# A change to a kernel

A Trainium2 kernel in raw Bass. Each change is traced through the code before it is run; then its result is given, and at the end why.

## The inputs

The reference program's inputs, by name, type and shape:

~~~text
x: float32 [6250, 512]
src: int32 [100000]
dst: int32 [100000]
L0_gnn_W1: float32 [512, 256]
L0_gnn_b1: float32 [256]
L0_gnn_W2: float32 [256, 512]
L0_gnn_b2: float32 [512]
L0_mix_kqv_w: float32 [512, 1536]
L0_mix_kqv_b: float32 [1536]
L0_mix_proj_w: float32 [512, 512]
L0_mix_proj_b: float32 [512]
L0_mix_n1_g: float32 [512]
L0_mix_n1_b: float32 [512]
L0_mix_n2_g: float32 [512]
L0_mix_n2_b: float32 [512]
L0_mix_mlp_w1: float32 [512, 512]
L0_mix_mlp_b1: float32 [512]
L0_mix_mlp_w2: float32 [512, 512]
L0_mix_mlp_b2: float32 [512]
L0_mix_w: float32 [256, 512]
L0_ffn_fc1_w: float32 [256, 512]
L0_ffn_fc1_b: float32 [256]
L0_ffn_fc2_w: float32 [256, 256]
L0_ffn_fc2_b: float32 [256]
~~~

## The kernel

This version passes the check below. Parts that the changes do not touch are left out, as marked.

~~~python
from contextlib import ExitStack
import numpy as np
import concourse.bass as bass
from concourse import mybir
F32, F32R, F16, BF16, I32 = (mybir.dt.float32, mybir.dt.float32r, mybir.dt.float16, mybir.dt.bfloat16,
                              mybir.dt.int32)
ALU, ACT = mybir.AluOpType, mybir.ActivationFunctionType
N, D, E = 6250, 512, 100000
P, NT = 125, 50
STEPS = NT // 2
HID, M, HL = 256, 256, 256
KC, KH = D // 128, HID // 128
# ... lines 13 to 19 stand in the diff
DST_BITS, SRC_BITS = 13, 13
KEY_BASE, BLANK_TILE = 1024, 60
# ... lines 22 to 27 left out
assert PAIRS % BP == 0 and EDGE_ROWS * EDGE_COLS == E
SORT = [(level, bit) for level in range(1, 18) for bit in reversed(range(level))]
# ... lines 30 to 35 left out
def sort_schedule(per_step):
    at, chunks = PRESORT, []
    while at < len(SORT):
        end = at + 1
        while end < len(SORT) and end - at < per_step and not turned(end):
            end += 1
        chunks.append((at, end))
        at = end
    return chunks
SORT_PARTS = sort_schedule(4)
SORTED = (len(SORT_PARTS) + 1) // 2
assert SORTED <= STEPS - 4
# ... lines 48 to 62 stand in the diff
TURN, SECOND, BETWEEN, THIRD, LAG = pair_counts()
LAST = STEPS + LAG
MORE_SLOTS = STEPS + 3 - LAG
SLOT = [u % 3 if u < MORE_SLOTS else (3 + u - MORE_SLOTS) % 7 for u in range(STEPS)]
USE = [SLOT[:u].count(SLOT[u]) for u in range(STEPS)]
IN_BANKS = STEPS - LAG + 1
EARLY = 2 * (STEPS - 2)
assert MORE_SLOTS >= 4 and IN_BANKS >= 1
# ... lines 71 to 79 left out
def build_program(nc, d):
    ctx = ExitStack()
    with ctx:
# ... lines 83 to 87 left out
        def sem(name):
            counters.append(new_sem(name))
            return counters[-1]
        def ev(name):
            if name not in events:
                events[name] = new_sem("ev_" + name)
            return events[name]
        ACC = sb("acc", NT * RW)
        STEP_WORDS, CONST_WORDS = 12736 + 2 * D, 6600
        EDGE_WORDS, LATE_WORDS, ATT_WORDS, RAW_AT = 2560, 7176, 10240, 10240 - RAW_WORDS
        with ExitStack() as shared:
            WEIGHTS, STEP, CONST = (shared.enter_context(nc.sbuf_tensor("sb_" + name, [128, words], F32)) for name, words in (
# ... lines 100 to 107 left out
        EDGE = WEIGHTS[:, LATE_WORDS:LATE_WORDS + EDGE_WORDS]
        ATT = WEIGHTS[:, LATE_WORDS + EDGE_WORDS:]
        def carver(region):
            at = [0]
            def take(*shape, dt=F32):
                n = int(np.prod(shape))
                words = n if dt in (F32, I32) else (n + 1) // 2
                v = region[:, at[0]:at[0] + words]
                at[0] += (words + 7) // 8 * 8
                assert at[0] <= region.shape[1] + 7, (at[0], region.shape)
                if dt is not F32:
                    v = v.bitcast(dt)
                    if dt is F16:
                        v = v[:, 0:n]
                if len(shape) == 2:
                    v = v.rearrange("p (a b) -> p a b", b=shape[1])
                elif len(shape) == 3:
                    v = v.rearrange("p (a b c) -> p a b c", b=shape[1], c=shape[2])
                return v
            return take
        words_of = lambda v: v.rearrange("p a b -> p (a b)")
        acc = ACC[:, :].rearrange("p (t f) -> p t f", f=RW)
        w1_grams = [W1_PARTS[:, h * UW:(h + 1) * UW] for h in (0, 1)]
        w1_rows = W1_PARTS[:, 2 * UW:2 * UW + 2 * KC * (HID + M)].rearrange("p (h c n) -> p h c n", h=2, c=KC)
# ... lines 132 to 135 left out
        raw_q = ATT[:, RAW_AT:]
        gram_q, fold_q, v_raw = raw_q[:, U_AT:F_AT], by_chunk(raw_q[:, F_AT:V_AT]), by_chunk(raw_q[:, V_AT:])
# ... lines 138 to 144 stand in the diff
        r_bits, up_bits, back_bits = (at_start(HID, dt=I32) for _ in range(3))
        at_start(3440)
        gnn1_raw = at_start(KC, HID)
# ... lines 148 to 156 stand in the diff
        slots = in_groups(2 * RING * RW)
        ring = slots.rearrange("p (s w) -> p s w", w=RW)
        ring_h = slots.bitcast(F16).rearrange("p (s w) -> p s w", w=2 * RW)
        HIGH, LOW_AND_ONE, ONE = slice(0, HID), slice(HID, 2 * HID + 1), slice(2 * HID, 2 * HID + 1)
        late = carver(ATT)
        mlp2_w, gnn2_w, fc1e, fc2_w = late(KC, D), late(KH, D), late(2, HL), late(2, HL)
# ... lines 163 to 175 stand in the diff
        b1_bc, bv_bc, bvp_bc, mb2_bc, b2_bc, fb2_bc = (
            const(HID), const(D), const(D), const(D), const(D), const(HL))
# ... lines 178 to 180 left out
        ones = const(128)
        neg_half, pos_half, neg_one, var4 = const(2), const(2), const(2), const(2, 2)
        eps_c = const(2)
# ... lines 184 to 196 stand in the diff
        s1_ = carver(STEP)
        s1_(2, KC, 2 * P)
# ... lines 199 to 205 left out
        rt, stat_junk, proj_w = s1_(2, HID), s1_(2, D), s1_(KC, D)
# ... lines 207 to 230 left out
        bank = [ctx.enter_context(nc.psum_tensor(f"bank{i}", [128, 512], F32)) for i in range(6)]
        BA, BB, BC, BD, BE, BF = bank
        turn_bank = ctx.enter_context(nc.psum_tensor("turn_bank", [128, COLS], F32))
        BG, BH = turn_bank[:, 0:512], turn_bank[:, 512:1024]
# ... lines 235 to 260 left out
        gathered = [new_sem(f"gathered{k}") for k in range(RING)]
# ... lines 262 to 266 left out
        (h_rows, tr, h_t, feat, feat_c, r_up, r_ok, kadd, hk_mm, qn, qt, qtc,
         y_mm, y_read, zadd, z_ok, m_mm, hits, g_mm, g_add, x_high) = (sem(n) for n in (
# ... lines 269 to 292 left out
        def _(sp):
# ... lines 294 to 302 left out
            sp.dma_start(dst_i[0:P], d["dst"].rearrange("(p j) -> p j", p=P)).then_inc(e_in, 16)
            for c in counters:
                sp.sem_inc(c, 1)
            sp.sem_inc(ev("counters_set"), 1)
            load_xt(passes[0])
# ... lines 308 to 314 stand in the diff
                sp.dma_start(t[:], s, allow_slow_non_contiguous=True).then_inc(rows_in, 16)
            table_v = rows(table)
# ... lines 317 to 329 left out
            def load_x2(t):
                sp.dma_start(x2[t.b][0:P], x_d[:, t.u * 2:t.u * 2 + 2, :]).then_inc(x2_ld[t.b], 16)
            sp.wait_ge(ev("rows_listed"), 1)
# ... lines 333 to 337 left out
            def load_yd(j, s):
                sp.wait_ge(y_st[s], 16 * (j + 1) + 1)
                sp.dma_start(y3[s][0:P], rows(y_d)[:, bass.ds(j * 4 + 2 * s, 2), :]).then_inc(y_ld[s], 16)
# ... lines 341 to 357 left out
            def load_xd(j, s):
                sp.dma_start(x3[0:P, s], x_d[:, bass.ds(j * 4 + 2 * s, 2), :]).then_inc(x3_ld[s], 16)
# ... lines 360 to 413 left out
            for k in range(7):
                sp.wait_ge(o_st[k], 16 * SLOT.count(k) + 1)
        @block.gpsimd
        def _(pool):
            blank = float(np.array((KEY_BASE + BLANK_TILE) << (SRC_BITS + 7) | 127 << DST_BITS, np.int32).view(np.float32))
            def loads(done, pairs):
                for t, s in pairs:
                    pool.dma_start(t, s, allow_slow_non_contiguous=True).then_inc(done, 16)
# ... lines 422 to 440 left out
            def row_scales(t):
                cols = slice(t.u * 2, t.u * 2 + 2)
# ... lines 443 to 448 left out
                pool.tensor_tensor(s12[0:P, cols], var4[0:P, 1], neg_half[0:P, :], ALU.pow).then_inc(scaled, 1)
                pool.wait_ge(scaled, t.u + 2)
            def low_halves(t):
                pool.wait_ge(r_high, t.u + 2)
                high, low = parted_h[t.b][0:P, :, 0:HID], parted_h[t.b][0:P, :, HID:2 * HID]
                pool.tensor_tensor(low, acc[0:P, t.u * 2:t.u * 2 + 2, 0:HID], high, ALU.subtract).then_inc(r_low, 1)
            for t in each_step(1):
# ... lines 456 to 458 left out
                if t.u == SORTED:
                    pool.wait_ge(ev("within"), 1)
                    pool.dma_start(iota_g, d["c_iota_g"]).then_inc(iota_in, 16)
# ... lines 462 to 464 left out
            pool.wait_ge(ev("rows_listed"), 1)
            issued = [0]
            def gathers(end):
                for n in range(issued[0], min(end, PAIRS)):
# ... lines 469 to 475 stand in the diff
                            in_offset=bass.IndirectOffsetOnAxis(ap=row_of[:, n, h:h + 1], axis=0)
                            ).then_inc(gathered[n % RING], 16)
                issued[0] = max(issued[0], min(end, PAIRS))
# ... lines 479 to 482 left out
            for v in range(LAST):
                gathers(TURN + sum(SECOND) + BETWEEN + sum(THIRD[:v]) + RING)
# ... lines 485 to 488 left out
        def _(pe):
# ... lines 490 to 527 left out
            bias_rows(BG, BH, vb_k, wt_k, kqb[:, 0:KC]).then_inc(made("k_grams")[0], 1)
# ... lines 529 to 534 left out
            fold(BE, qt_raw, wt, (0, 1)).then_inc(made("q_folds")[0], 1)
            def q_and_v(u):
                if u == 0:
                    first_grams((BG, BH), qt_raw).then_inc(made("q_grams")[0], 1)
                elif u == 1:
                    pe.wait_ge(*made("q_grams_kept"))
                    last_gram(BG, qt_raw)
                    bias_rows(BG, BH, vb_q, wt, kqb[:, KC:2 * KC]).then_inc(made("q_rest")[0], 1)
# ... lines 543 to 551 left out
            def product(bk, t, m, rhs):
                for c in range(KC):
                    high, low = (v[:, t.b, c, m * P:(m + 1) * P].bitcast(F32R) for v in (xh, xl))
# ... lines 555 to 558 left out
            def gram_product(bk, t, m, grams):
                odd = lambda v: v.rearrange("p (b i) -> p b i", i=128)
                outs = (bk[0:P, :], bk[0:P, 128:128 + M], bk[0:P, 256:256 + M], odd(bk[0:P, :])[:, 1::2, :])
                for c in range(KC):
                    at, n = (0, D) if c == 0 else (D + (c - 1) * M, M)
                    first, second = (v[:, at:at + n].bitcast(F32R) if c < 3 else odd(v[:, at:at + n].bitcast(F32R)) for v in grams)
                    high, low = (v[:, t.b, c, m * P:(m + 1) * P].bitcast(F32R) for v in (xh, xl))
# ... lines 566 to 574 left out
            def k_products(t, m):
# ... lines 576 to 578 left out
                gram_product((BA, BE)[m], t, m, w1_grams).then_inc(k_mm, 1)
# ... lines 580 to 582 left out
            def turn_keys(i):
                pe.wait_ge(sort_ok, sort_ops(i) + 1)
                for b in range(8):
                    mm = pe.transpose(turn_bank[:, b * 128:(b + 1) * 128], keys[i % 2][:, b * 128:(b + 1) * 128], ident[:, :])
                mm.then_inc(sort_tr, 1)
            def turn_for(part):
                if part < len(SORT_PARTS) and turned(SORT_PARTS[part][0]):
                    turn_keys(SORT_PARTS[part][0])
# ... lines 591 to 609 stand in the diff
                    pe.wait_ge(*made("q_folds_kept"))
                k_products(t, 1)
# ... lines 612 to 639 left out
            def q_product(t, m):
# ... lines 641 to 643 left out
                gram_product((BA, BG)[m], t, m, w2_grams).then_inc(k_mm, 1)
# ... lines 645 to 648 left out
            def groups(count):
                for n in range(group_at[0], group_at[0] + count):
# ... lines 651 to 666 stand in the diff
                pe.wait_ge(rows_in, 5 * 16 + 1)
                for c in range(KC):
# ... lines 669 to 672 left out
            def phase2(t, last):
                banks, counts = (BC, BD), spread(SECOND[t.u], 8)
                for m in (0, 1):
# ... lines 676 to 678 left out
                    for c in range(KC):
                        high, low = (v[:, t.b, c, m * P:(m + 1) * P].bitcast(F32R) for v in (xh, xl))
# ... lines 681 to 738 left out
            groups(TURN - TURN // 2)
# ... lines 740 to 742 left out
            def transposes(t):
                pe.wait_ge(h_rows, t.g + 2)
                pe.wait_ge(h_t, t.g * 2 + 1)
                for bk, cs in ((BF, (0, 1)), (BG, (2, 3))):
                    for i, c in enumerate(cs):
                        for m in (0, 1):
# ... lines 749 to 755 stand in the diff
                if i == 1:
                    pe.wait_ge(dl, max(1, t.u - LAG + 1))
                for c in (2 * i, 2 * i + 1):
                    for k in range(KC):
# ... lines 760 to 772 stand in the diff
                pe.wait_ge(ev_fc, 33)
                for i in range(2):
# ... lines 775 to 779 left out
            def acc_transposes(t):
                if t.u <= IN_BANKS:
                    pe.wait_ge(h_t, min(2 * STEPS, (t.u + LAG) * 2) + 1)
# ... lines 783 to 789 stand in the diff
                                          acc[0:P, t.u * 2 + m, c * 128:(c + 1) * 128], ident[0:P, 0:P])
                mm.then_inc(a_tr, 1)
            def w2_products(t):
                pe.wait_ge(a_t, t.u + 2)
                for m in (0, 1):
                    for c in range(KH):
                        mm = pe.matmul((BF, BG)[m][0:P, :], accT[:, c, m * P:(m + 1) * P], gnn2_w[:, c, :],
# ... lines 797 to 843 left out
            transposes(steps[0])
            groups(BETWEEN)
# ... lines 846 to 857 stand in the diff
                    if 0 <= b + 1:
# ... lines 859 to 868 stand in the diff
                    if a == 2:
# ... lines 870 to 884 stand in the diff
                    more = b + 2 < STEPS
                    if a == STEPS:
                        for m in (0, 1):
                            x1_opened(steps[b + 1], m)
                        x1_products(steps[b + 1])
                    ll_transposes(steps[b])
# ... lines 891 to 906 stand in the diff
            act.wait_ge(ev("consts"), 1)
            def stats(t):
                act.wait_ge(x_ld[t.b], t.loads * 16 + 17)
                act.wait_ge(st_sq, t.u + 1)
                for i in (0, 1):
                    act.activation(stat_junk[0:P, i], x_in[0:P, t.b, i], ACT.Copy,
                                   accum_out=sum_x[0:P, bass.ds(t.u * 2 + i, 1)]).then_inc(st_sum, 1)
                act.wait_ge(st_sum, t.u * 2 + 3)
                act.activation(nmean[0:P, bass.ds(t.u * 2, 2)], sum_x[0:P, bass.ds(t.u * 2, 2)], ACT.Copy,
# ... lines 916 to 921 left out
            def copy_hT(t, dst):
                for i, bk in ((0, BF), (1, BG)):
                    act.wait_ge(tr, t.g * 2 + i + 2)
                    act.copy(dst[:, t.s, 2 * i:2 * i + 2, :].rearrange("p a b -> p (a b)"), bk[:, 0:500]).then_inc(h_t, 1)
# ... lines 926 to 940 left out
            def kept(done, copies):
                for out, src, scale in copies:
                    mm = act.activation(out, src, ACT.Copy, scale=scale)
                mm.then_inc(made(done)[0], 1)
# ... lines 945 to 963 left out
            for t in each_step(1):
# ... lines 965 to 974 left out
                act.activation(acc[0:P, t.u * 2:t.u * 2 + 2, 0:HID], rt[0:P], ACT.Relu).then_inc(r_ok, 1)
                act.wait_ge(r_st[t.b], 16 * (t.u // 2) + 1)
                act.activation(parted_h[t.b][0:P, :, 0:HID], rt[0:P], ACT.Relu).then_inc(r_high, 1)
# ... lines 978 to 983 left out
            act.wait_ge(ev("rows_listed"), 1)
            act.copy(w2_halves[0][:, 0:V_AT].bitcast(F32R), raw_q[:, 0:V_AT]).then_inc(ev("q_high"), 1)
            def roots(first, end, even, odd, done):
                act.wait_ge(y_ok[0], even + 1)
                act.wait_ge(y_ok[1], odd + 1)
                act.activation(tmp_a[0:P, first:end], mv[0:P, first:end, 1], ACT.Sqrt, bias=eps_c[0:P, 1:2]).then_inc(ev(done), 1)
# ... lines 990 to 1077 left out
        def _(dve):
            dve.wait_ge(ev("counters_set"), 1)
            n_self = [0]
            def seq(inst):
                n_self[0] += 1
                inst.then_inc(dve_self, 1)
                dve.wait_ge(dve_self, n_self[0] + 1)
            def ts(out, in0, a, op0, b=None, op1=ALU.bypass):
                seq(dve.tensor_scalar(out, in0, a, b, op0, op1))
# ... lines 1087 to 1092 left out
            dve.drain().then_inc(ev("consts"), 1)
# ... lines 1094 to 1151 left out
            sorted_keys = keys[len(SORT) % 2]
# ... lines 1153 to 1156 left out
            def low_parts(t):
                dve.wait_ge(x_high, t.n + 2)
                dve.tensor_tensor(xl[:, t.b].bitcast(F32R), xt[:, t.b], xh[:, t.b], ALU.subtract).then_inc(split, 1)
            def gained(name, kt, weights, vb, b_cols, dots, sums):
# ... lines 1161 to 1176 left out
                dve.drain().then_inc(made(name)[0], 1)
# ... lines 1178 to 1183 left out
            dve.drain().then_inc(made("n1_columns")[0], 1)
# ... lines 1185 to 1187 left out
            dve.drain().then_inc(made("gnn1_squares")[0], 1)
# ... lines 1189 to 1199 left out
            dve.drain().then_inc(made("r_scales")[0], 1)
# ... lines 1201 to 1205 left out
            dve.drain().then_inc(made("r_down")[0], 1)
# ... lines 1207 to 1212 left out
            dve.drain().then_inc(made("gnn1_split")[0], 1)
# ... lines 1214 to 1228 left out
            dve.drain().then_inc(made("k_split")[0], 1)
            sort_stages(0, PRESORT)
            def q_and_v(u):
                if u == 1:
                    dve.wait_ge(*made("q_rest_kept"))
                    row_bias(bqw_bc, BG, BH, half_q)
                    dve.drain().then_inc(made("q_row")[0], 1)
                elif u == 2:
# ... lines 1237 to 1243 left out
                    dve.drain().then_inc(made("v_centred")[0], 1)
# ... lines 1245 to 1256 left out
            def kqw_rows(t, m, bk, row, ready):
                dve.wait_ge(w_mm, t.g * 2 + ready + 1)
                dve.wait_ge(ex, t.g * 2 + 1)
                dve.scalar_tensor_tensor(out=kw[0:P, m], in0=bk, scalar=s12[0:P, t.u * 2 + m:t.u * 2 + m + 1],
                                         in1=row[0:P, :], op0=ALU.mult, op1=ALU.add).then_inc(w_ok, 1)
            def square_sums(t, m, bk, x_rows):
                dve.wait_ge(k_mm, t.g * 2 + m + 2)
                dve.wait_ge(ex, t.g * 2 + 1)
                dve.scalar_tensor_tensor(out=kk[0:P, m], in0=bk[0:P, :], scalar=s12_sq[0:P, t.u * 2 + m:t.u * 2 + m + 1],
                                         in1=x_rows[0:P, m], op0=ALU.mult, op1=ALU.mult,
                                         accum_out=hsq[0:P, m:m + 1]).then_inc(sq, 1)
            own1 = Chain(dve_own[0], 1)
# ... lines 1269 to 1284 stand in the diff
                    seq(dve.tensor_tensor(end_g[0:NT, :], BG[0:NT, 0:1], after_tile[0:NT, :], ALU.add))
                    dve.wait_ge(iota_in, 16)
# ... lines 1287 to 1310 stand in the diff
            for t in each_step(1):
                own1.start(t)
                if t.u == 0:
                    seq(dve.memset(kps[0:P], 0.0))
# ... lines 1315 to 1317 left out
                for m in (0, 1):
                    square_sums(t, m, (BA, BE)[m], x_in[:, t.b])
                    kqw_rows(t, m, (BB, BF)[m][0:P, HID:HID + M], bkw_bc, m + 1)
                    dve.wait_ge(r_high, t.u + 1)
                    dve.scalar_tensor_tensor(out=rt[0:P, m], in0=(BB, BF)[m][0:P, 0:HID], scalar=s1[0:P, t.u * 2 + m:t.u * 2 + m + 1],
                                             in1=b1_bc[0:P, :], op0=ALU.mult, op1=ALU.add).then_inc(r_up, 1)
# ... lines 1324 to 1326 left out
                dve.tensor_tensor(kps[0:P], kps[0:P], kp[0:P], ALU.add).then_inc(kadd, 1)
# ... lines 1328 to 1330 left out
                if t.u == STEPS - 2:
                    dve.wait_ge(ev("v_high"), 1)
                    seq(dve.tensor_tensor(w2_values[1].bitcast(F32R), v_raw, w2_values[0], ALU.subtract))
# ... lines 1334 to 1358 stand in the diff
            one_hots(0)
            one_hots(1)
# ... lines 1361 to 1365 left out
            dve.drain().then_inc(ev("hk"), 1)
            add_groups(TURN // 2)
            dve.wait_ge(ev("q_high"), 1)
            seq(dve.tensor_tensor(w2_halves[1][:, 0:V_AT].bitcast(F32R), raw_q[:, 0:V_AT], w2_halves[0][:, 0:V_AT], ALU.subtract))
            dve.drain().then_inc(ev("q_split"), 1)
# ... lines 1371 to 1391 left out
            dve.drain().then_inc(ev("kptv"), 1)
# ... lines 1393 to 1396 left out
            dve.drain().then_inc(ev("pmat"), 1)
            add_groups(TURN - TURN // 2)
            def scales(first, end, needs, done):
                dve.wait_ge(ev(needs), 1)
                cols = slice(first, end)
                seq(dve.reciprocal(s1[0:P, cols], tmp_a[0:P, cols]))
                dve.scalar_tensor_tensor(out=nm12[0:P, cols], in0=mv[0:P, cols, 0], scalar=-1.0, in1=s1[0:P, cols],
                                         op0=ALU.mult, op1=ALU.mult).then_inc(ev(done), 1)
            def mlp_gains():
# ... lines 1406 to 1409 left out
                dve.drain().then_inc(ev("m1b_ok"), 1)
            def phase2(t, more, last):
                counts = spread(SECOND[t.u], 8)
# ... lines 1413 to 1438 left out
                for m, bk in enumerate((BC, BD)):
                    dve.wait_ge(y_mm, t.u * 2 + m + 2)
                    dve.scalar_tensor_tensor(out=y_out[0:P, t.s, m], in0=bk[0:P, :], scalar=s12[0:P, bass.ds(t.u * 2 + m, 1)],
                                             in1=bvp_bc[0:P, :], op0=ALU.mult, op1=ALU.add).then_inc(y_read, 1)
# ... lines 1443 to 1451 left out
            def late_weights():
# ... lines 1453 to 1457 left out
                dve.drain().then_inc(ev("w2_scaled"), 1)
            dve.wait_ge(rows_in, 6 * 16 + 1)
            def skip_rows(t):
# ... lines 1461 to 1463 left out
                dve.tensor_tensor(z3[0:P, t.s], x3[0:P, t.s], y3[t.s][0:P], ALU.add).then_inc(zadd, 1)
                dve.wait_ge(zadd, t.u + 2)
                own3(dve.tensor_tensor(z3[0:P, t.s], z3[0:P, t.s], mb2_bc[0:P, :].unsqueeze(1).to_broadcast([P, 2, D]),
                                       ALU.add))
            def z_rows(t):
                own3.wait()
                dve.wait_ge(m_mm, t.u + 2)
                for m, bk in ((0, BC), (1, BD)):
                    mm = dve.tensor_tensor(z3[0:P, t.s, m], z3[0:P, t.s, m], bk[0:P, :], ALU.add)
# ... lines 1473 to 1479 stand in the diff
                                                  in1=z[0:P, m], op0=ALU.mult, op1=ALU.add)
                mm.then_inc(with_b2, 1)
            def x1_rows(t):
# ... lines 1483 to 1499 left out
                dve.tensor_scalar(ve[0:P, t.s], mv4[0:P, t.s, :, 1], EPS1, None, ALU.add).then_inc(var_ok, 1)
            def ll_rows(t):
# ... lines 1502 to 1512 left out
                cols = t4[0:P].rearrange("p (c m) -> p c m", m=2)
                dve.wait_ge(ll_tr, t.u + 1)
                dve.scalar_tensor_tensor(out=ll[0:P], in0=cols[:, :, 0], scalar=nms[0:P, t.s:t.s + 1], in1=cols[:, :, 1],
                                         op0=ALU.add, op1=ALU.add).then_inc(llr, 1)
# ... lines 1517 to 1520 left out
            def out_rows(t):
                dve.wait_ge(f2, t.u + 2)
                dve.wait_ge(o_ok, t.u + 1)
                dve.scalar_tensor_tensor(out=dlt[0:P], in0=BB[0:P, 0:HL], scalar=0.5, in1=quarter[0:P, t.s],
                                         op0=ALU.mult, op1=ALU.add).then_inc(dl, 1)
                dve.wait_ge(dl, t.u + 2)
                dve.wait_ge(xu, t.u + 2)
                for m in (0, 1):
                    o = z_of(t)[0:P, m].rearrange("p (c m) -> p c m", m=2)
                    mm = dve.tensor_tensor(o, o, dlt[0:P].unsqueeze(2).to_broadcast([P, HL, 2]), ALU.add)
                mm.then_inc(o_ok, 1)
# ... lines 1532 to 1538 stand in the diff
                    late_weights()
                if a < STEPS:
                    if 0 <= b + 1:
                        add_b2(steps[b + 1])
# ... lines 1543 to 1556 stand in the diff
                        add_b2(steps[b + 2])
                    if b + 1 < STEPS:
# ... lines 1559 to 1571 stand in the diff
    "L0_mix_proj_b": (D,), "L0_mix_n1_g": (D,), "L0_mix_n1_b": (D,), "L0_mix_n2_g": (D,), "L0_mix_n2_b": (D,),
    "L0_mix_mlp_w1": (D, D), "L0_mix_mlp_b1": (D,), "L0_mix_mlp_w2": (D, D), "L0_mix_mlp_b2": (D,),
    "L0_ffn_fc1_b": (HL,), "L0_ffn_fc2_b": (HL,),
}
def shape_constants():
# ... lines 1577 to 1584 stand in the diff
    at = np.linspace(0.0, 1.0, D, dtype=np.float32) * np.float32(D // 2 - 1)
    low = np.clip(np.floor(at).astype(np.int32), 0, D // 2 - 2)
    w = at - low.astype(np.float32)
    interp = np.zeros((D, D // 2), np.float32)
    interp[np.arange(D), low] = np.float32(1) - w
    interp[np.arange(D), low + 1] += w
    c["interp"] = interp
    return {"c_" + name: np.ascontiguousarray(v) for name, v in c.items()}
# ... lines 1593 to 1610 left out
~~~

## The check

Each version is built for the chip and then run in the instruction-level simulator with its race detector on. The run must end, and the outputs must be finite and agree with the reference within bounds. A version can fail by a data race, a semaphore race, a deadlock, NaN or inf, wrong values, a read of memory that it has not written, or a refusal by the build. The simulator fills memory that was never written with NaN and refuses most reads of bytes that still belong to an earlier tile.

## Change 1, to the kernel above

~~~diff
--- before.py
+++ after.py
@@ -13,7 +13,9 @@
 RW = HID + 1
 EDGE_ROWS, EDGE_COLS = P, E // P
 COLS = 1024
-PAIRS = E // 256 + NT
+BLOCKS = E // 128
+GROUPS = BLOCKS + NT
+PAIRS = (GROUPS + 1) // 2
 BP = 4
 BATCHES = PAIRS // BP
 RING = 3 * BP
@@ -48,15 +50,16 @@
 def pair_counts():
     turn, second, between = 8, [8] * STEPS, 8
     start, third, lag = turn + sum(second) + between, [], 1
-    while start + sum(third) < PAIRS - NT + 2:
-        third.append(min(8, PAIRS - NT + 2 - start - sum(third)))
+    needed = lambda u: (BLOCKS + 2 * u + 3) // 2
+    while start + sum(third) < needed(0):
+        third.append(min(8, needed(0) - start - sum(third)))
     lag = len(third) + 1
     while start + sum(third) < PAIRS:
-        third.append(min(8 if len(third) < STEPS else 4, PAIRS - start - sum(third)))
+        third.append(min(8, PAIRS - start - sum(third)))
     third += [0] * (STEPS + lag - len(third))
     done = lambda v: start + sum(third[:v])
     assert done(len(third)) == PAIRS
-    assert all(done(lag + u - 1) >= PAIRS - NT + 2 * u + 2 for u in range(STEPS))
+    assert all(done(lag + u - 1) >= min(PAIRS, needed(u)) for u in range(STEPS))
     return turn, second, between, third, lag
 def spread(count, parts):
     return [count * (i + 1) // parts - count * i // parts for i in range(parts)]
@@ -138,7 +141,7 @@
         raw_a = carver(ATT[:, 0:RAW_AT])
         kt_raw, wt, wt_k, vb_q, vb4 = raw_a(KC, D), raw_a(KC, M), raw_a(KC, M), raw_a(KC, 128), raw_a(KC, 128)
         raw_a(D)
-        s12_sq = raw_a(NT)
+        s12_sq, iota_p = raw_a(NT), raw_a(P)
         vg4 = words_of(wt_k)[:, 0:D].rearrange("p (c n) -> p c n", c=KC)
         at_start = carver(ACC)
         w1_sq, r_norm, r_scale, r_back = at_start(KC, HID), at_start(HID), at_start(HID), at_start(HID)
@@ -148,9 +151,9 @@
         src_i, dst_i, src_row = at_start(EDGE_COLS, dt=I32), at_start(EDGE_COLS, dt=I32), at_start(EDGE_COLS)
         lane_row, src_key = at_start(EDGE_COLS), at_start(EDGE_COLS, dt=I32)
         at_turn = carver(ATT[:, 0:V_AT])
-        pick, tile_at = at_turn(4, PAIRS), at_turn(PAIRS)
+        pick, tile_at = at_turn(8, PAIRS, dt=F16), at_turn(2 * PAIRS, dt=F16)
         x2 = [ATT[:, RAW_WORDS:RAW_WORDS + 2 * D], STEP[:, STEP_WORDS - 2 * D:]]
-        src_f, dst_f = x2
+        src_parts, dst_parts = ([v[:, i * D:(i + 1) * D].bitcast(F16) for i in (0, 1)] for v in x2)
         x2 = [v.rearrange("p (a b) -> p a b", b=D) for v in x2]
         in_groups = carver(LATE)
         hit = [in_groups(2 * BP, P, dt=F16), in_groups(2 * BP, P, dt=F16)]
@@ -163,13 +166,12 @@
         hT3, z_first, accT, t4 = late(2, KC, 2 * P), [late(2, D) for _ in range(3)], late(KH, 2 * P), late(D)
         edge = carver(EDGE)
         keys = [edge(COLS), edge(COLS)]
-        last_bits, last_tile, within, iota_p = edge(4, dt=I32), edge(4), edge(4, NT), edge(P)
+        last_bits, last_tile, within = edge(8, dt=I32), edge(8), edge(8, NT)
         in_edge = carver(EDGE)
-        iota_g, past = in_edge(PAIRS), in_edge(PAIRS, dt=F16)
+        iota_g, past, pair_off = in_edge(2 * PAIRS), in_edge(2 * PAIRS, dt=F16), in_edge(2 * PAIRS, dt=I32)
+        row_of, pair_at, lanes_at = iota_g.bitcast(I32).rearrange("p (n h) -> p n h", h=2), past, in_edge(PAIRS)
         key_bits = carver(EDGE)(COLS, dt=I32)
         pair_at = iota_g
-        in_edge = carver(EDGE)
-        row_of, lane_of = in_edge(PAIRS, 2, dt=I32), in_edge(PAIRS, 2, dt=F16)
         const = carver(CONST)
         ident = const(128)
         pmat = const(KH, D)
@@ -184,13 +186,13 @@
         n1g, n1b, n2g, n2b = const(KC), const(KC), const(KC), const(KC)
         kqb, m1b, f1b, mean_w = const(2 * KC), const(KC), const(2), const(128)
         iota_h, r_down = const(P, dt=F16), const(2)
-        pair_off = const(PAIRS, dt=I32)
+        lane_of = [lanes_at, const(PAIRS)]
         sum_x, nmean, ssq = const(NT), const(NT), const(NT)
         s1, s12, sinv12, nm12, tmp_a, tmp_b = (const(NT) for _ in range(6))
         mv = const(NT, 2)
         stat6 = const(2, 6)
         ones_h = const(128, dt=F16)
-        after_tile, end_g, part4 = const(1), const(1), const(4)
+        after_tile, end_g, part8 = const(1), const(1), const(8)
         ks_bc = const(M)
         zero_row = const(M)
         mvs, tiny, quiet, pool_tiny = const(2, 2), const(1), const(2), const(2)
@@ -308,7 +310,7 @@
             load_rows(passes[0])
             load_xt(passes[1])
             load_rows(passes[1])
-            for t, s in ((ident, "ident"), (iota_p, "iota_p"), (after_tile, "after_tile"), (part4, "part4")):
+            for t, s in ((ident, "ident"), (iota_p, "iota_p"), (after_tile, "after_tile"), (part8, "part8")):
                 sp.dma_start(t[:, :], d["c_" + s]).then_inc(c_in, 16)
             for t, s in ((fb2_bc, d["L0_ffn_fc2_b"].partition_broadcast(128)), (n2g, col(d["L0_mix_n2_g"])),
                          (n2b, col(d["L0_mix_n2_b"])), (m1b, col(d["L0_mix_mlp_b1"])), (f1b, col(d["L0_ffn_fc1_b"]))):
@@ -469,7 +471,7 @@
                     if n == 0:
                         pool.wait_ge(w_mm, STEPS * 2 + 1)
                     if n >= RING:
-                        pool.wait_ge(g_mm, n - RING + 2)
+                        pool.wait_ge(g_mm, 2 * (n - RING) + 3)
                     for h in (0, 1):
                         pool.indirect_dma_start(
                             out=ring[:, n % RING * 2 + h, 0:HID], out_offset=None, in_=table,
@@ -591,19 +593,22 @@
             def sort_part(u):
                 if u == SORTED + 1:
                     pe.wait_ge(ev("within"), 1)
-                    for q in range(4):
-                        mm = pe.matmul(BG[0:NT, 0:1], within[:, q, :], ones[:, 0:1], start=q == 0, stop=q == 3)
+                    for q in range(8):
+                        mm = pe.matmul(BG[0:NT, 0:1], within[:, q, :], ones[:, 0:1], start=q == 0, stop=q == 7)
                     mm.then_inc(ev("pe_ends"), 1)
                 elif u == SORTED + 2:
                     pe.wait_ge(ev("past"), 1)
-                    pe.matmul(BH[:, 0:PAIRS], ones_h[0:NT, :], past[0:NT, :], start=True, stop=True).then_inc(ev("pe_tiles"), 1)
+                    for i, bk in ((0, BG), (1, BH)):
+                        mm = pe.matmul(bk[:, 0:PAIRS], ones_h[0:NT, :], past[0:NT, i * PAIRS:(i + 1) * PAIRS], start=True, stop=True)
+                    mm.then_inc(ev("pe_tiles"), 1)
                 elif u in (SORTED + 3, SORTED + 4):
-                    values, needs, done = ((dst_f, "picks", "pe_rows"), (src_f, "rows_read", "pe_lanes"))[u - SORTED - 3]
+                    needs, done = (("picks", "pe_rows"), ("rows_read", "pe_lanes"))[u - SORTED - 3]
                     pe.wait_ge(ev(needs), 1)
-                    for h, bk in enumerate((BG, BH)):
-                        for q in range(4):
-                            mm = pe.matmul(bk[:, 0:PAIRS], values[:, q * 256 + h * 128:q * 256 + (h + 1) * 128], pick[:, q, :],
-                                           start=q == 0, stop=q == 3)
+                    for bk, parts in ((BG, dst_parts), (BH, src_parts)):
+                        for q in range(8):
+                            for i, part in enumerate(parts):
+                                mm = pe.matmul(bk[:, 0:PAIRS], part[:, q * 128:(q + 1) * 128], pick[:, q, :],
+                                               start=q + i == 0, stop=q + i == 8)
                     mm.then_inc(ev(done), 1)
             def phase1(t, last):
                 if t.u == 0:
@@ -651,16 +656,12 @@
                     if n % BP == 0:
                         pe.wait_ge(hits, n // BP + 2)
                     pe.wait_ge(gathered[n % RING], 32 * (n // RING + 1))
-                    if n >= 2:
-                        pe.wait_ge(g_add, n)
                     for h in (0, 1):
-                        bk, one_hot, row = (BE, BH)[n % 2], hit[n // BP % 2][:, n % BP * 2 + h, :], ring_h[:, n % RING * 2 + h]
-                        if h == 0:
-                            pe.matmul(bk[0:P, 0:RW], one_hot, row[:, LOW_AND_ONE], start=True, stop=False)
-                        mm = pe.matmul(bk[0:P, 0:HID], one_hot, row[:, HIGH], start=False, stop=False)
-                        if h == 1:
-                            mm = pe.matmul(bk[0:P, 0:RW], one_hot, row[:, LOW_AND_ONE], start=False, stop=True)
-                    mm.then_inc(g_mm, 1)
+                        if n > 0:
+                            pe.wait_ge(g_add, 2 * n + h)
+                        bk, one_hot, row = (BE, BH)[h], hit[n // BP % 2][:, n % BP * 2 + h, :], ring_h[:, n % RING * 2 + h]
+                        pe.matmul(bk[0:P, 0:RW], one_hot, row[:, LOW_AND_ONE], start=True, stop=False)
+                        pe.matmul(bk[0:P, 0:HID], one_hot, row[:, HIGH], start=False, stop=True).then_inc(g_mm, 1)
                 group_at[0] += count
             def mlp_bias():
                 pe.wait_ge(w1_in, 16)
@@ -749,7 +750,7 @@
                             last = pe.transpose(bk[:, i * 250 + m * P:i * 250 + m * P + P],
                                                 h3[0:P, m, c * 128:(c + 1) * 128], ident[0:P, 0:P])
                     last.then_inc(tr, 1)
-            def features(t, i):
+            def features(t, i, between):
                 bk = (BA, BB)[i]
                 pe.wait_ge(h_t, t.g * 2 + 3)
                 pe.wait_ge(feat_c, t.g * 2 + i + 1)
@@ -760,13 +761,17 @@
                         last = pe.matmul(bk[:, (c % 2) * 250:(c % 2) * 250 + 2 * P],
                                          mlp1_w[:, k, c * 128:(c + 1) * 128], hT3[:, t.s, k, :],
                                          start=k == 0, stop=k == KC - 1)
+                    if c == 2 * i:
+                        groups(between)
                 last.then_inc(feat, 1)
-            def mlp2(t, i):
+            def mlp2(t, i, between):
                 pe.wait_ge(feat_c, t.u * 2 + i + 2)
                 for m in (0, 1):
                     for k in (2 * i, 2 * i + 1):
                         mm = pe.matmul((BC, BD)[m][0:P, :], gT3[:, k, m * P:(m + 1) * P], mlp2_w[:, k, :],
                                        start=k == 0, stop=k == KC - 1)
+                    if m == 0:
+                        groups(between)
                 if i == 1:
                     mm.then_inc(m_mm, 1)
             def tail_weights():
@@ -783,7 +788,7 @@
                     pe.wait_ge(x1_ok, t.u + 1)
                 else:
                     pe.wait_ge(dl, t.u - 1)
-                pe.wait_ge(g_add, PAIRS - NT + 2 * t.u + 2 + 1)
+                pe.wait_ge(g_add, BLOCKS + 2 * t.u + 2 + 1)
                 for c in range(KH):
                     for m in (0, 1):
                         mm = pe.transpose(sums_bank(t)[:, c * 250 + m * P:c * 250 + (m + 1) * P],
@@ -846,12 +851,12 @@
             pe.wait_ge(y_read, 2 * STEPS + 1)
             for v in range(LAST):
                 a, b = v, v - LAG
-                counts = spread(THIRD[v], 4)
+                counts = spread(THIRD[v], 8)
                 if a < STEPS:
                     if 0 <= b + 1:
                         acc_transposes(steps[b + 1])
-                    features(steps[a], 0)
-                    groups(counts[0])
+                    features(steps[a], 0, counts[0])
+                    groups(counts[1])
                     if b + 1 == 0:
                         pe.wait_ge(late_in, 2 * 16 + 1)
                         pe.wait_ge(ev("w2_scaled"), 1)
@@ -859,10 +864,10 @@
                         w2_products(steps[b + 1])
                     if 0 <= b:
                         ll_transposes(steps[b])
-                    features(steps[a], 1)
+                    features(steps[a], 1, counts[2])
                     if 0 <= b:
                         fc1(steps[b])
-                    groups(counts[1])
+                    groups(counts[3])
                     pe.wait_ge(z_ok, a + 1)
                     if a == 0:
                         pe.wait_ge(w2m_in, 16)
@@ -870,15 +875,15 @@
                         tail_weights()
                     if 0 <= b:
                         pe.wait_ge(gl, b + 2)
-                    mlp2(steps[a], 0)
-                    groups(counts[2])
+                    mlp2(steps[a], 0, counts[4])
+                    groups(counts[5])
                     if 0 <= b:
                         fc2(steps[b])
-                    mlp2(steps[a], 1)
+                    mlp2(steps[a], 1, counts[6])
                     if a + 1 < STEPS:
                         pe.wait_ge(x1_ok, max(0, b + 2) + 1)
                         transposes(steps[a + 1])
-                    groups(counts[3])
+                    groups(counts[7])
                     if a + 1 == STEPS:
                         acc_transposes(steps[b + 2])
                 else:
@@ -891,16 +896,12 @@
                     if more:
                         acc_transposes(steps[b + 2])
                         x1_opened(steps[b + 2], 0)
-                    groups(counts[0])
                     fc1(steps[b])
                     if more:
                         x1_opened(steps[b + 2], 1)
-                    groups(counts[1])
                     fc2(steps[b])
-                    groups(counts[2])
                     if more:
                         x1_products(steps[b + 2])
-                    groups(counts[3])
         @block.scalar
         def _(act):
             act.wait_ge(ev("counters_set"), 1)
@@ -1269,16 +1270,20 @@
             def rank_part(u):
                 if u == SORTED:
                     dve.wait_ge(sort_ok, sort_n[0] + 1)
-                    ts(key_bits, sorted_keys.bitcast(I32), 2 ** DST_BITS - 1, ALU.bitwise_and)
-                    seq(dve.tensor_copy(dst_f, key_bits))
-                    ts(key_bits, sorted_keys.bitcast(I32), DST_BITS, ALU.logical_shift_right, 2 ** SRC_BITS - 1, ALU.bitwise_and)
-                    seq(dve.tensor_copy(src_f, key_bits))
-                    last_keys = sorted_keys.bitcast(I32).rearrange("p (q c) -> p q c", c=256)[:, :, 255]
+                    in_word = 2 ** DST_BITS - 1
+                    for parts, shift, low in ((dst_parts, 0, 63), (src_parts, DST_BITS, 127)):
+                        for part, bits in zip(parts, (in_word - low, low)):
+                            if shift:
+                                ts(key_bits, sorted_keys.bitcast(I32), shift, ALU.logical_shift_right, bits, ALU.bitwise_and)
+                            else:
+                                ts(key_bits, sorted_keys.bitcast(I32), bits, ALU.bitwise_and)
+                            seq(dve.tensor_copy(part, key_bits))
+                    last_keys = sorted_keys.bitcast(I32).rearrange("p (q c) -> p q c", c=128)[:, :, 127]
                     ts(last_bits, last_keys, SRC_BITS + 7, ALU.logical_shift_right)
                     ts(last_tile, last_bits, float(KEY_BASE), ALU.subtract)
                     seq(dve.tensor_copy(iota_h[:, :], iota_p[:, :]))
-                    dve.tensor_tensor(within, last_tile.unsqueeze(2).to_broadcast([128, 4, NT]),
-                                      iota_p[:, 0:NT].unsqueeze(1).to_broadcast([128, 4, NT]), ALU.is_le
+                    dve.tensor_tensor(within, last_tile.unsqueeze(2).to_broadcast([128, 8, NT]),
+                                      iota_p[:, 0:NT].unsqueeze(1).to_broadcast([128, 8, NT]), ALU.is_le
                                       ).then_inc(ev("within"), 1)
                 elif u == SORTED + 1:
                     dve.wait_ge(ev("pe_ends"), 1)
@@ -1287,24 +1292,27 @@
                     dve.tensor_scalar(past[0:NT, :], iota_g[0:NT, :], end_g[0:NT, 0:1], None, ALU.is_ge).then_inc(ev("past"), 1)
                 elif u == SORTED + 2:
                     dve.wait_ge(ev("pe_tiles"), 1)
-                    seq(dve.tensor_scalar(pair_off[0:1, :], BH[0:1, 0:PAIRS], float(NT - 1), float(RW), ALU.min, ALU.mult))
-                    seq(dve.tensor_tensor(pair_at, iota_g, BH[:, 0:PAIRS], ALU.subtract))
-                    seq(dve.tensor_scalar(tile_at, BH[:, 0:PAIRS], -128.0, None, ALU.mult))
-                    for q in range(4):
-                        mm = dve.tensor_scalar(pick[:, q, :], pair_at, part4[:, q:q + 1], None, ALU.is_equal)
+                    for i, bk in ((0, BG), (1, BH)):
+                        cols = slice(i * PAIRS, (i + 1) * PAIRS)
+                        dve.tensor_scalar(pair_off[0:1, cols], bk[0:1, 0:PAIRS], float(NT - 1), float(RW), ALU.min, ALU.mult)
+                        dve.tensor_tensor(pair_at[:, cols], iota_g[:, cols], bk[:, 0:PAIRS], ALU.subtract)
+                        mm = dve.tensor_scalar(tile_at[:, cols], bk[:, 0:PAIRS], -128.0, None, ALU.mult)
                     seq(mm)
-                    dve.drain().then_inc(ev("picks"), 1)
-                elif u == SORTED + 3:
-                    dve.wait_ge(ev("pe_rows"), 1)
-                    for h, bk in ((0, BG), (1, BH)):
-                        mm = dve.tensor_copy(row_of[:, :, h], bk[:, 0:PAIRS])
-                    mm.then_inc(ev("rows_read"), 1)
-                elif u == SORTED + 4:
-                    dve.wait_ge(ev("pe_lanes"), 1)
-                    for h, bk in ((0, BG), (1, BH)):
-                        mm = dve.tensor_tensor(lane_of[:, :, h], bk[:, 0:PAIRS], tile_at, ALU.add)
-                    seq(mm)
-                    dve.drain().then_inc(ev("rows_listed"), 1)
+                    blocks_picked(0, "picks")
+                elif u in (SORTED + 3, SORTED + 4):
+                    i = u - SORTED - 3
+                    dve.wait_ge(ev(("pe_rows", "pe_lanes")[i]), 1)
+                    dve.tensor_copy(row_of.rearrange("p n h -> p (n h)")[:, i * PAIRS:(i + 1) * PAIRS], BG[:, 0:PAIRS])
+                    seq(dve.tensor_tensor(lane_of[i], BH[:, 0:PAIRS], tile_at[:, i * PAIRS:(i + 1) * PAIRS], ALU.add))
+                    if i == 0:
+                        blocks_picked(1, "rows_read")
+                    else:
+                        dve.drain().then_inc(ev("rows_listed"), 1)
+            def blocks_picked(i, done):
+                for q in range(8):
+                    mm = dve.tensor_scalar(pick[:, q, :], pair_at[:, i * PAIRS:(i + 1) * PAIRS], part8[:, q:q + 1], None, ALU.is_equal)
+                seq(mm)
+                dve.drain().then_inc(ev(done), 1)
             def sort_part(part):
                 if part < len(SORT_PARTS):
                     sort_stages(*SORT_PARTS[part])
@@ -1334,25 +1342,27 @@
                     dve.drain().then_inc(ev("v_split"), 1)
             def one_hots(q):
                 if q > 1:
-                    dve.wait_ge(g_mm, BP * (q - 1) + 1)
-                dve.tensor_tensor(hit[q % 2], iota_h.unsqueeze(1).to_broadcast([128, 2 * BP, P]),
-                                  lane_of.rearrange("p n h -> p (n h)")[:, q * 2 * BP:(q + 1) * 2 * BP].unsqueeze(2).to_broadcast(
-                                      [128, 2 * BP, P]), ALU.is_equal).then_inc(hits, 1)
+                    dve.wait_ge(g_mm, 2 * BP * (q - 1) + 1)
+                for k in range(2 * BP):
+                    g = 2 * BP * q + k
+                    mm = dve.tensor_scalar(hit[q % 2][:, k, :], iota_h[:, :], lane_of[g // PAIRS][:, g % PAIRS:g % PAIRS + 1], None,
+                                           ALU.is_equal)
+                mm.then_inc(hits, 1)
             added, offs = [0], {}
             def add_groups(count):
-                for n in range(added[0], added[0] + count):
-                    if n % BP == 0:
+                for i in range(2 * added[0], 2 * (added[0] + count)):
+                    if i % BP == 0:
                         _, here = nc.values_load_multi_w_load_instructions(
-                            pair_off[0:1, n:n + BP], engines=[mybir.EngineType.DVE], min_val=0, max_val=(NT - 1) * RW,
+                            pair_off[0:1, i:i + BP], engines=[mybir.EngineType.DVE], min_val=0, max_val=(NT - 1) * RW,
                             skip_runtime_bounds_check_because="the offsets are clamped where they are written")
-                        offs.update(zip(range(n, n + BP), here))
-                    dve.wait_ge(g_mm, n + 2)
-                    if n > 0:
-                        dve.wait_ge(g_add, n + 1)
-                    dst = ACC[0:P, bass.ds(offs[n], RW)]
-                    dve.tensor_tensor(dst, dst, (BE, BH)[n % 2][0:P, 0:RW], ALU.add).then_inc(g_add, 1)
-                    if n % BP == BP - 1 and n // BP + 2 < BATCHES:
-                        one_hots(n // BP + 2)
+                        offs.update(zip(range(i, i + BP), here))
+                    dve.wait_ge(g_mm, i + 2)
+                    if i > 0:
+                        dve.wait_ge(g_add, i + 1)
+                    dst = ACC[0:P, bass.ds(offs[i], RW)]
+                    dve.tensor_tensor(dst, dst, (BE, BH)[i % 2][0:P, 0:RW], ALU.add).then_inc(g_add, 1)
+                    if i % (2 * BP) == 2 * BP - 1 and i // (2 * BP) + 2 < BATCHES:
+                        one_hots(i // (2 * BP) + 2)
                 added[0] += count
             dve.wait_ge(w_mm, STEPS * 2 + 1)
             seq(dve.memset(ring_h[:, :, ONE], 1.0))
@@ -1473,7 +1483,7 @@
                 mm.then_inc(z_ok, 1)
             def add_b2(t):
                 dve.wait_ge(z_ld[SLOT[t.u]], 16 * USE[t.u] + 17)
-                dve.wait_ge(g_add, PAIRS - NT + 2 * t.u + 2 + 1)
+                dve.wait_ge(g_add, BLOCKS + 2 * t.u + 2 + 1)
                 z = z_of(t)
                 for m in (0, 1):
                     mm = dve.scalar_tensor_tensor(out=z[0:P, m], in0=b2_bc[0:P, :], scalar=acc[0:P, t.u * 2 + m, HID:RW],
@@ -1532,7 +1542,7 @@
             steps = each_step(0)
             for v in range(LAST):
                 a, b = v, v - LAG
-                counts = spread(THIRD[v], 4)
+                counts = spread(THIRD[v], 8)
                 if a == 2:
                     scales(EARLY, NT, "other_roots", "other_scales")
                 elif a == 3:
@@ -1543,14 +1553,14 @@
                     skip_rows(steps[a])
                     if 0 <= b + 1:
                         x1_rows(steps[b + 1])
-                    add_groups(counts[0] + counts[1])
+                    add_groups(sum(counts[0:4]))
                     if 0 <= b:
                         out_rows(steps[b])
                     if 0 <= b + 1:
                         ll_rows(steps[b + 1])
-                    add_groups(counts[2])
+                    add_groups(sum(counts[4:7]))
                     z_rows(steps[a])
-                    add_groups(counts[3])
+                    add_groups(counts[7])
                 else:
                     if a == STEPS:
                         add_b2(steps[b + 1])
@@ -1559,13 +1569,11 @@
                         x1_rows(steps[b + 1])
                     if a > STEPS and b + 3 < STEPS:
                         add_b2(steps[b + 3])
-                    add_groups(counts[0] + counts[1])
                     if b + 1 < STEPS:
                         ll_rows(steps[b + 1])
                     out_rows(steps[b])
                     if a == STEPS:
                         add_b2(steps[b + 3])
-                    add_groups(counts[2] + counts[3])
 IN_SHAPES = {
     "x": (N, D), "src": (E,), "dst": (E,), "L0_gnn_W1": (D, HID), "L0_gnn_b1": (HID,), "L0_gnn_W2": (HID, D),
     "L0_gnn_b2": (D,), "L0_mix_kqv_w": (D, 3 * D), "L0_mix_kqv_b": (3 * D,), "L0_mix_proj_w": (D, D),
@@ -1577,8 +1585,8 @@
     k = np.arange(128)
     c = {
         "after_tile": (k + 1).astype(np.float32)[:, None],
-        "part4": (4 * k[:, None] + np.arange(4)).astype(np.float32),
-        "iota_g": np.tile(np.arange(PAIRS, dtype=np.float32), (128, 1)),
+        "part8": (8 * k[:, None] + np.arange(8)).astype(np.float32),
+        "iota_g": np.tile(np.arange(2 * PAIRS, dtype=np.float32), (128, 1)),
         "iota_p": np.tile(np.arange(P, dtype=np.float32), (128, 1)),
         "ident": np.eye(128, dtype=np.float32),
     }
~~~

### Trace

1. The diff, hunk by hunk.
- Constants: `BLOCKS`=781, `GROUPS`=831, `PAIRS`=416 (was 440), `BATCHES`=104.
- `pair_counts`: new `needed`, last entries up to 8.
- SBUF views: `iota_p` goes to `raw_a`; `pick`, `tile_at`, `src_parts`, `dst_parts` are F16; `iota_g`, `past`, `pair_off` have 832 columns; `row_of` lies over `iota_g`; `lane_of` is two F32 halves (EDGE and CONST); `part8` replaces `part4`.
- Pool: `g_mm` wait becomes `2 * (n - RING) + 3`.
- PE `sort_part`: 8 sub-blocks, banks BG and BH.
- PE `groups`: one accumulation per h, BE for h=0, BH for h=1, one `g_mm` per h.
- PE `features`, `mlp2`: take `between` groups. `g_add` thresholds use `BLOCKS`. The step loop spreads by 8; the tail issues no groups.
- DVE: `rank_part`, `blocks_picked`, `one_hots`, `add_groups`, `add_b2`, and the step loop with `sum(counts[0:4])`, `sum(counts[4:7])`, `counts[7]`.
- Host constants: `part8`, wider `iota_g`.

2. Schedule counts. start = 8+200+8 = 216. `needed(0)` = 784//2 = 392, so 176 pairs make 22 entries of 8 and lag = 23. The remaining 24 pairs make three more entries of 8. `third` is 8 for v=0..24, then 0; LAST=48. Assertion: done(22)=392≥392, done(23)=400≥393, done(24)=408≥394, done(25)=416. 416 % 4 = 0. The build assertions hold.

3. Do the EDGE views fit and keep their data? Sorting views: 1024+1024+8+8+400 = 2464 words. Later views: `iota_g` 0..832, `past` ..1248, `pair_off` ..2080, `lanes_at` ..2496, of 2560. `len(SORT)` = 153, so `sorted_keys` is keys[1], and `key_bits` covers keys[0]. `past` and `pair_off` cover keys[1] only after the `within` step, and `lanes_at` covers `within` only after "pe_ends". The retained line `pair_at = iota_g` overrides the tuple's `past`, so `pair_at` shares bytes with `row_of`. The copy for i=0 writes words 0..415, already used by `blocks_picked(0)`. `blocks_picked(1)` reads 416..831, and only afterwards does i=1 overwrite them. This closes.

4. Does `iota_p` collide in ATT? It starts at 2048+1024+1024+512+512+512+56 = 5688 and rounds to end at 5816. The carver assertion needs this within RAW_AT = 10240 - RAW_WORDS (+7). With RAW_WORDS at most 4431, `src_parts` ends at 5455 or below, short of 5688. The value of RAW_WORDS is left out. `pick` and `tile_at` take 1664+416 = 2080 words, less than the former 2200. CONST swaps 440 words for 416.

5. Are the fp16 values exact? Rows split into multiples of 64 up to 8128 and 0..63; lane words into multiples of 128 and 0..127; `tile_at` is a multiple of 128 down to -6400. All fit 11 significant bits. In the pick matmuls `start=q + i == 0` holds once and `stop=q + i == 8` once. Each output is 416 fp32 columns, inside a bank. Group 831 gets tile 50, clamped for the offset to 49; its block is 781, whose lanes become negative or 1407, so it adds zeros.

6. Does the last `HIGH` matmul leave column 256 unstopped? The first matmul, `start=True`, writes all 257 columns. The Trainium skill (PSUM) states that `last_mm` behaves as flag 0, so on the chip the sum is there to read. The `g_mm` increment sits on the second matmul, and matmuls complete in program order.

7. Semaphore arithmetic, counters starting at 1. After group i, `g_mm` = i+2; DVE waits for i+2. Pool for pair n waits for both groups of n-RING. One-hot batch q waits for 8(q-1) groups. On PE, `if n > 0: pe.wait_ge(g_add, 2 * n + h)` waits until group 2(n-1)+h has been added, which frees that bank. Tile completion: `BLOCKS + 2u + 2 + 1` at u=24 is 832, reachable. The thresholds are right, but PE can now run only one pair ahead of the DVE: a pair uses both banks. Formerly a pair used one bank and two pairs could be outstanding.

8. Does that reduced lead still suit the two programs in the step loop? For a first trip, v=0: b=-23, so DVE runs no `out_rows`; counts are [1]*8. PE issues each pair while DVE reaches `sum(counts[0:4])`, then `sum(counts[4:7])`. The sixth and seventh pairs precede or lie inside `mlp2(steps[a], 1, counts[6])`, and `z_rows`, which waits for `m_mm`, comes after DVE has them added. No cycle appears in the printed lines there.

9. Trip v=23: a=23, b=0. Pairs run from 216+8*23 = 400. PE issues 400 and 401 around `features(…, 0, …)`, 402 inside `features(…, 1, …)`, and 403 after `fc1`. DVE's `add_groups(sum(counts[0:4]))` covers pairs 400..403, groups 800..807, leaving `g_add` = 809. DVE then enters `out_rows(steps[0])`, whose first line is `dve.wait_ge(f2, t.u + 2)`: f2 ≥ 2.

10. PE in the same trip runs `mlp2(steps[a], 0, counts[4])`, then `groups(counts[5])`, and only then `fc2(steps[b])`. Pair 404 waits for `g_add` ≥ 808 and ≥ 809: both hold. Pair 405, h=0, waits for `g_add` ≥ 810, that is, group 808 added from BE. Group 808 belongs to `add_groups(sum(counts[4:7]))`, after `out_rows` in DVE's stream.

11. Can f2 reach 2 without `fc2(steps[0])`? The increment line of `fc2` is left out. `out_rows` reads `BB[0:P, 0:HL]` right after the f2 wait as its second-layer result, and every printed counter wait of this kind counts from base 1. The first call of `fc2` is this one, with b=0. So DVE waits for `fc2(0)`, PE stands before it at pair 405, and pair 405 waits for DVE to add pair 404. The cycle does not depend on timing: both engines follow their queues in order.

12. Did the old counts avoid it? Old `counts[2]` = 2 placed pairs n and n+1 before `fc2`, with waits `g_add ≥ n` and ≥ n+1. These asked only for n-2 and n-1 added, both done by DVE before `out_rows`. The same two-pair lead is what the new bank assignment removes.

13. Remaining places. In the tail (v≥25) no groups remain on either side, so the counts agree. Phase 2's interleaving is largely left out. At v=24 the same cycle would recur.

14. Weighing: layouts, fp16 splitting, index arithmetic and thresholds close. The one fault is the circular wait at v=23: PE at `g_add` ≥ 810, DVE at f2 ≥ 2. It is met on every schedule, before outputs complete, and no earlier fault was found. The forecast is a deadlock.

Verdict before the run: it deadlocks (chance of passing: 4 in 100).

### Result

The version deadlocked.

~~~text
DeadlockException: Deadlock detected!
simulate(): machine quiescent with 18 timeline(s) still parked — deadlock:
  Core 0: DVE waits for PE, PE waits for DVE.
  Core 0: DVE is stuck at I-25866 (EventSemaphore, just before kernel.py:1499): s_w2_products (Sem195) is 1 and must be >= 2. PE I-12195 (Matmult, kernel.py:801) would add 1, but comes 8 instructions after I-12
~~~

## Trying a fix

The message parks DVE before kernel.py:1499, at `w2_products` >= 2 with the count 1; PE would add 1 at line 801. It is cut before PE's stuck instruction is named. So this is trip v=22, b+1=0, one trip before the cycle in steps 9 to 11. DVE likely waits in `x1_rows(steps[0])`, after adding 392 pairs, so `g_add` is 785. PE issues pair 392, but pair 393, `groups(counts[1])` before `w2_products`, asks for `pe.wait_ge(g_add, 2 * n + h)` = 786. The two-bank pair set this off. DVE must add all but one of the pairs PE issues ahead of the awaited work: one before `x1_rows`, five before `out_rows`, since six precede `fc2`. Moving additions on DVE keeps PE's interleaving and the bank guard; `z_rows` already has enough.

~~~diff
--- before.py
+++ after.py
@@ -1552,12 +1552,13 @@
                         add_b2(steps[b + 1])
                     skip_rows(steps[a])
+                    add_groups(counts[0])
                     if 0 <= b + 1:
                         x1_rows(steps[b + 1])
-                    add_groups(sum(counts[0:4]))
+                    add_groups(sum(counts[1:5]))
                     if 0 <= b:
                         out_rows(steps[b])
                     if 0 <= b + 1:
                         ll_rows(steps[b + 1])
-                    add_groups(sum(counts[4:7]))
+                    add_groups(sum(counts[5:7]))
                     z_rows(steps[a])
                     add_groups(counts[7])
~~~

Pair 392 is added before `x1_rows`, so 393 can issue and PE reaches `w2_products`. Five additions before `out_rows` let the sixth pair issue and PE reach `fc2`. Each moved addition needs only a pair that PE issues before the work DVE awaits next. Totals stay eight per trip. The risk is an ACT dependence in left-out lines at v=22, where `ll_rows` now follows the fifth pair, or a race or wrong value so far hidden. A pass is likely. Chance of passing: 85 in 100.

The patched version passed the check.

The pass bears out the two-bank cycle and the recounted leads; the patched version was not run on a chip. The patch cures the fault: pair order, bank waits and the change's layout stay. In each trip that still has additions, `x1_rows` and `out_rows`, where called, now follow one more addition than before. The addition moved before `out_rows` was not tested alone. The placing of the stop in `x1_rows` and the ACT risk rested on left-out lines. No printed place is left to mend.

## Why change 1 failed

The deciding rule comes from the code: an in-order stream must not wait for work that the other issues only behind a wait which the first stream's own later work has to satisfy. Before the change each pair used one bank and waited only for pair n-2, so both pairs ahead of `w2_products` needed nothing from the current trip. A chip would hang too: the Trainium skill on debugging hangs lists unsatisfiable semaphore waits as a cause. Not run on a chip.

The trace in hindsight. The cycle that the trace named was not the one that stopped the run. Step 7 found the mechanism, the lead cut to one pair; steps 8 to 11 missed the first wait that it blocks, one trip earlier.

Step 9, "leaving `g_add` = 809. DVE then enters `out_rows(steps[0])`", is false: the run never gets there, because DVE already stops in trip 22, likely in `x1_rows`. Step 14, "The one fault is the circular wait at v=23", is false: the cycle around `w2_products` comes first. Its next claim, "It is met on every schedule", is false for the same reason: trip 22 stops both engines before they reach that wait.

The `fc2` cycle of steps 10 and 11 is likely real, but no run reached it; step 11 guessed the left-out increment of `fc2`. The patched version does not have it. Step 4 rested on the left-out `RAW_WORDS`; the patched version keeps that layout and passed the check.

To carry over. When a change makes each unit of work hold more of the shared buffers, here both PSUM banks instead of one, recount the producer's lead and check every cross-engine wait between two adds in the consumer's loop, starting at the first trip where each conditional call becomes active.
